# Division of the fourth-power work between ScalarE and VectorE in the attention phase

A Trainium2 kernel in raw Bass, reviewed for correctness before it was run.

## The reference

~~~python
import numpy as np
import jax
import jax.numpy as jnp
def _softmax(x, axis=-1):
    return jax.nn.softmax(x, axis=axis)
def _gelu(x):
    return jax.nn.gelu(x, approximate=True)
def _silu(x):
    return jax.nn.silu(x)
def _sigmoid(x):
    return jax.nn.sigmoid(x)
def _layernorm(x, axis=-1, eps=1e-05):
    m = jnp.mean(x, axis=axis, keepdims=True)
    v = jnp.var(x, axis=axis, keepdims=True)
    return (x - m) / jnp.sqrt(v + eps)
def _scatter_add(tgt, idx, src, axis=0):
    return tgt.at[idx].add(src)
def _segment_sum(src, seg, n):
    return jax.ops.segment_sum(src, seg, n)
kernel_name = 'mk_adaln_d1_jaxref_r4_21b4d1'
def setup_inputs(seed: int=0):
    np.random.seed(seed)
    _w = jnp.asarray
    def _L0_attn_setup():
        import jax, jax.numpy as jnp
        import numpy as np
        B, N, E, H = (1, 1024, 512, 16)
        D = E // H
        DEGREE = 4
        LN_EPS = 1e-05
        ROPE_BASE = 10000.0
        def rope_cos_sin(n, d):
            inv_freq = 1.0 / ROPE_BASE ** (jnp.arange(0, d, 2, dtype=jnp.float32) / d)
            t = jnp.arange(n, dtype=jnp.float32)[:, None] * inv_freq[None, :]
            return (jnp.cos(t), jnp.sin(t))
        def apply_rope(x, cos, sin):
            x1, x2 = jnp.split(x, 2, axis=-1)
            c = cos[None, :, None, :]
            s = sin[None, :, None, :]
            return jnp.concatenate([x1 * c - x2 * s, x1 * s + x2 * c], axis=-1)
        def layernorm(x, scale, bias, eps=LN_EPS):
            m = jnp.mean(x, axis=-1, keepdims=True)
            v = jnp.var(x, axis=-1, keepdims=True)
            return (x - m) * jax.lax.rsqrt(v + eps) * scale + bias
        def polynomial_attention(q, k, v, degree, is_causal):
            a = jnp.einsum('bhnd,bhmd->bhnm', q, k) ** degree
            if is_causal:
                a = jnp.tril(a)
            denom = jnp.sum(a, axis=-1, keepdims=True)
            return jnp.einsum('bhnm,bhmd->bhnd', a / denom, v)
        key = jax.random.key(seed)
        k0, k1, k2 = jax.random.split(key, 3)
        x = jax.random.normal(k0, (B, N, E), dtype=jnp.float32)
        w_qkv = jax.random.normal(k1, (E, 3 * E), dtype=jnp.float32) * (1.0 / np.sqrt(E))
        w_out = jax.random.normal(k2, (E, E), dtype=jnp.float32) * (1.0 / np.sqrt(E))
        ln_scale = jnp.ones((D,), dtype=jnp.float32)
        ln_bias = jnp.zeros((D,), dtype=jnp.float32)
        return {'x': x, 'w_qkv': w_qkv, 'w_out': w_out, 'ln_scale': ln_scale, 'ln_bias': ln_bias}
    _L0_attn_in = _L0_attn_setup()
    def _L0_ffn_setup():
        import jax, jax.numpy as jnp
        import numpy as np
        def _sparsify_2to4(h):
            B, S, I = h.shape
            g = h.reshape(B, S, I // 4, 4)
            a = jnp.abs(g)
            _, idx = jax.lax.top_k(a, 2)
            pos = jnp.arange(4)
            mask = (pos == idx[..., 0:1]) | (pos == idx[..., 1:2])
            return (g * mask.astype(g.dtype)).reshape(B, S, I)
        key = jax.random.key(seed)
        k1, k2, k3, k4 = jax.random.split(key, 4)
        B, S, H, I = (4, 512, 512, 2048)
        x = jax.random.normal(k1, (B, S, H), dtype=jnp.float32)
        w_gate = jax.random.normal(k2, (H, I), dtype=jnp.float32) / np.sqrt(H)
        w_up = jax.random.normal(k3, (H, I), dtype=jnp.float32) / np.sqrt(H)
        w_down = jax.random.normal(k4, (I, H), dtype=jnp.float32) / np.sqrt(I)
        return {'x': x, 'w_gate': w_gate, 'w_up': w_up, 'w_down': w_down}
    _L0_ffn_in = _L0_ffn_setup()
    _L0_c = _w((lambda *s: np.random.randn(*s).astype(np.float32) * 0.05)(1, 512))
    _L0_wmod = _w((lambda *s: np.random.randn(*s).astype(np.float32) * 0.05)(512, 6 * 512) * 512 ** (-0.5))
    _d = {'L0_attn_x': _L0_attn_in['x'], 'L0_attn_w_qkv': _L0_attn_in['w_qkv'], 'L0_attn_w_out': _L0_attn_in['w_out'], 'L0_attn_ln_scale': _L0_attn_in['ln_scale'], 'L0_attn_ln_bias': _L0_attn_in['ln_bias'], 'L0_ffn_w_gate': _L0_ffn_in['w_gate'], 'L0_ffn_w_up': _L0_ffn_in['w_up'], 'L0_ffn_w_down': _L0_ffn_in['w_down'], 'L0_c': _L0_c, 'L0_wmod': _L0_wmod}
    _x0 = _d['L0_attn_x']
    _d['L0_attn_x'] = jax.random.normal(jax.random.fold_in(jax.random.key(seed), 1), (1, 4096, 512), dtype=_x0.dtype)
    del _x0
    return _d
def reference(L0_attn_x, L0_attn_w_qkv, L0_attn_w_out, L0_attn_ln_scale, L0_attn_ln_bias, L0_ffn_w_gate, L0_ffn_w_up, L0_ffn_w_down, L0_c, L0_wmod):
    def _L0_attn_ref(x, w_qkv, w_out, ln_scale, ln_bias):
        import jax, jax.numpy as jnp
        import numpy as np
        B, N, E, H = (1, 1024, 512, 16)
        D = E // H
        DEGREE = 4
        LN_EPS = 1e-05
        ROPE_BASE = 10000.0
        def rope_cos_sin(n, d):
            inv_freq = 1.0 / ROPE_BASE ** (jnp.arange(0, d, 2, dtype=jnp.float32) / d)
            t = jnp.arange(n, dtype=jnp.float32)[:, None] * inv_freq[None, :]
            return (jnp.cos(t), jnp.sin(t))
        def apply_rope(x, cos, sin):
            x1, x2 = jnp.split(x, 2, axis=-1)
            c = cos[None, :, None, :]
            s = sin[None, :, None, :]
            return jnp.concatenate([x1 * c - x2 * s, x1 * s + x2 * c], axis=-1)
        def layernorm(x, scale, bias, eps=LN_EPS):
            m = jnp.mean(x, axis=-1, keepdims=True)
            v = jnp.var(x, axis=-1, keepdims=True)
            return (x - m) * jax.lax.rsqrt(v + eps) * scale + bias
        def polynomial_attention(q, k, v, degree, is_causal):
            a = jnp.einsum('bhnd,bhmd->bhnm', q, k) ** degree
            if is_causal:
                a = jnp.tril(a)
            denom = jnp.sum(a, axis=-1, keepdims=True)
            return jnp.einsum('bhnm,bhmd->bhnd', a / denom, v)
        b, n, e = x.shape
        proj = x @ w_qkv
        q, k, v = jnp.split(proj, 3, axis=-1)
        q = q.reshape(b, n, H, D)
        k = k.reshape(b, n, H, D)
        v = v.reshape(b, n, H, D)
        cos, sin = rope_cos_sin(n, D)
        q = apply_rope(q, cos, sin)
        k = apply_rope(k, cos, sin)
        q = q.transpose(0, 2, 1, 3)
        k = k.transpose(0, 2, 1, 3)
        v = v.transpose(0, 2, 1, 3)
        q = layernorm(q, ln_scale, ln_bias)
        k = layernorm(k, ln_scale, ln_bias)
        out = polynomial_attention(q, k, v, DEGREE, True)
        out = out.transpose(0, 2, 1, 3).reshape(b, n, e)
        out = out @ w_out
        return out
    def _L0_ffn_ref(x, w_gate, w_up, w_down):
        import jax, jax.numpy as jnp
        import numpy as np
        def _sparsify_2to4(h):
            B, S, I = h.shape
            g = h.reshape(B, S, I // 4, 4)
            a = jnp.abs(g)
            _, idx = jax.lax.top_k(a, 2)
            pos = jnp.arange(4)
            mask = (pos == idx[..., 0:1]) | (pos == idx[..., 1:2])
            return (g * mask.astype(g.dtype)).reshape(B, S, I)
        h = jax.nn.silu(jnp.einsum('bsh,hi->bsi', x, w_gate)) * jnp.einsum('bsh,hi->bsi', x, w_up)
        h_sparse = _sparsify_2to4(h)
        return jnp.einsum('bsi,ih->bsh', h_sparse, w_down)
    x = L0_attn_x
    mod = (_silu(L0_c) @ L0_wmod).reshape(L0_c.shape[0], 6, 1, -1)
    sa, ca, ga, sb, cb, gb = (mod[:, 0], mod[:, 1], mod[:, 2], mod[:, 3], mod[:, 4], mod[:, 5])
    ga = (2 * (ga >= 0) - 1) * jnp.maximum(jnp.abs(ga), 0.25)
    gb = (2 * (gb >= 0) - 1) * jnp.maximum(jnp.abs(gb), 0.25)
    h = _layernorm(x, axis=-1) * (1 + ca) + sa
    x = x + ga * _L0_attn_ref(h, L0_attn_w_qkv, L0_attn_w_out, L0_attn_ln_scale, L0_attn_ln_bias)
    h = _layernorm(x, axis=-1) * (1 + cb) + sb
    x = x + gb * _L0_ffn_ref(h, L0_ffn_w_gate, L0_ffn_w_up, L0_ffn_w_down)
    return x
_drawn_inputs = setup_inputs
def setup_inputs(seed=0):
    import zlib
    import numpy as np
    out = dict(_drawn_inputs(seed))
    spreads = {'L0_attn_ln_scale': (1.0, 0.6), 'L0_attn_ln_bias': (0.0, 2.0)}
    factors = {'L0_attn_w_qkv': 3.977, 'L0_attn_w_out': 3.865}
    for name, (base, spread) in spreads.items():
        noise = np.random.default_rng([zlib.crc32(name.encode()), seed]).standard_normal(out[name].shape)
        drawn = base * np.exp(spread * noise) if base else spread * noise
        out[name] = jnp.asarray(drawn.astype(out[name].dtype))
    for name, factor in factors.items():
        out[name] = (out[name] * factor).astype(out[name].dtype)
    return out
~~~

## The kernel before

This version passed the check below.

Parts that the change does not touch are left out, as marked.

~~~python
from contextlib import ExitStack
import numpy as np
import concourse.bass as bass
from concourse import mybir
F32 = mybir.dt.float32
F32R = mybir.dt.float32r
BF16 = mybir.dt.bfloat16
F16 = mybir.dt.float16
I32 = mybir.dt.int32
ALU = mybir.AluOpType
ACT = mybir.ActivationFunctionType
AX = mybir.AxisListType
RMAX = bass.bass_isa.ReduceOp.max
P = 128
N = 4096
E = 512
H = 16
D = E // H
INNER = 2048
KT = E // P
NB = N // P
CHUNK = 512
NCH = N // CHUNK
BPC = CHUNK // P
HPG = P // D
NG = H // HPG
EPS = 1e-5
Q_PARTS = (0, 0, 1, 1)
K_PARTS = (0, 1, 0, 1)
ROPE_BASE = 10000.0
def setup_phase(nc, keep, w_parts, ins):
    with ExitStack() as ctx:
        sb = lambda name, shape, dt=F32: ctx.enter_context(nc.sbuf_tensor(name, shape, dt))
        sem = lambda name: ctx.enter_context(nc.semaphore(name))
# ... lines 35 to 45 left out
        mod_ps = [ctx.enter_context(nc.psum_tensor(f"mod_ps{s}", [P, E], F32)) for s in range(6)]
# ... lines 47 to 129 left out
def projection_phase(nc, keep, w_parts, first_k, first_q, ins, qk_scr, v_scr):
    with ExitStack() as ctx:
        sb = lambda name, shape, dt=F32: ctx.enter_context(nc.sbuf_tensor(name, shape, dt))
        pb = lambda name, shape: ctx.enter_context(nc.psum_tensor(name, shape, F32))
        sem = lambda name: ctx.enter_context(nc.semaphore(name))
        ident, cols, eps = keep["ident"], keep["cols"], keep["eps"]
        QK = 2 * E
        QKH = 2 * H
        HALF = D // 2
        PRODUCTS = ((0, 0), (0, 1), (1, 0))
# ... lines 140 to 204 left out
        FIRST, PEELED, LAST = -2, 6, NB + 2
        def live(t):
            return not isinstance(t, int) or 0 <= t < NB
        def steps(eng, step):
            for s in range(FIRST, PEELED):
# ... lines 210 to 215 left out
        def wait(eng, s, value):
            if not isinstance(value, int) or value > 0:
                eng.wait_ge(s, value)
        def dmas(t, par):
# ... lines 220 to 299 left out
                    wait(dve, rot_ready, t)
                    table = rope[odd]
                    dve.tensor_tensor(rot_cos[:, :, :], qk_ps[odd][:, :, :],
                                      table[:, 0:1, :].broadcast_to([P, QKH, D]), ALU.mult)
                    dve.tensor_tensor(rot_sin[:, :, 0:HALF], qk_ps[odd][:, :, HALF:D],
                                      table[:, 1:2, 0:HALF].broadcast_to([P, QKH, HALF]), ALU.mult)
                    dve.tensor_tensor(rot_sin[:, :, HALF:D], qk_ps[odd][:, :, 0:HALF],
                                      table[:, 1:2, HALF:D].broadcast_to([P, QKH, HALF]), ALU.mult).then_inc(parts_ready, 1)
                if live(s + 1):
                    t = s + 1
                    wait(dve, hT_ready, t + 1)
                    wait(dve, v_summed, t - 1)
                    dve.tensor_copy(hT_parts[odd][0][:, :, :], hT[:, :, :]).then_inc(hT_rounded, 1)
                if live(s - 2):
                    t = s - 2
                    wait(dve, csq_ready, t + 1)
                    dve.tensor_reduce(hvar[:, :], csq[:, :, :], AX.X, ALU.add).then_inc(hvar_ready, 1)
                if live(s + 2):
                    t = s + 2
                    wait(dve, x_loaded[par], dmas(t, par) + 16)
                    wait(dve, xrstd_done, t)
                    dve.bn_stats(x_stats[:, :], x_in[par][:, :]).then_inc(xstat_done, 1)
                    wait(dve, xstat_done, t * 2 + 1)
                if live(s - 3):
                    t = s - 3
                    wait(dve, qkT_ready, t + 1)
                    wait(dve, round_stored[odd], dmas(t, odd))
                    dve.tensor_copy(qk_round[odd][:, :, :].rearrange("p c n -> p (c n)"), qkT[:, :]).then_inc(round_ready, 1)
                if live(s + 2):
                    wait(dve, xn_ready, s + 2)
                    dve.sem_inc(aggregate_open, 1)
                    dve.bn_aggr(x_mv[:, :], x_stats[:, :]).then_inc(xstat_done, 1)
                if live(s - 2):
                    t = s - 2
                    wait(dve, hstd_ready, t + 1)
                    dve.reciprocal(hrstd[:, :], hstd[:, :]).then_inc(hrstd_ready, 1)
                if live(s + 2):
                    t = s + 2
                    wait(dve, xstd_done, t + 1)
                    dve.reciprocal(x_rstd[:, :], x_std[:, :]).then_inc(xrstd_done, 1)
                if live(s - 2):
                    t = s - 2
                    wait(dve, hrstd_ready, t + 1)
                    wait(dve, turned, t)
                    dve.tensor_tensor(qkn[:, :, :], cent[par][:, :, :],
                                      hrstd[:, :].unsqueeze(2).broadcast_to([P, QKH, D]), ALU.mult).then_inc(qkn_ready, 1)
                if live(s + 2):
                    t = s + 2
                    wait(dve, xrstd_done, t + 1)
                    wait(dve, xT_ready, t - 1)
                    dve.tensor_scalar(xn[par][:, :], x_in[par][:, :], x_mv[:, 0:1], x_rstd[:, :],
                                      ALU.subtract, ALU.mult).then_inc(xn_ready, 1)
                if live(s - 1):
                    t = s - 1
                    wait(dve, rot_ready, t + 1)
                    dve.tensor_reduce(hsum[:, :], rot[:, :, :], AX.X, ALU.add).then_inc(hsum_done, 1)
                    wait(dve, hsum_done, t + 1)
                    wait(dve, cent_ready, t)
                    dve.tensor_scalar(hmean[:, :], hsum[:, :], 1.0 / D, None, ALU.mult).then_inc(hmean_ready, 1)
            steps(dve, step)
        @block.scalar
        def _(act):
            def step(s, par):
                odd = 1 - par
                if live(s + 1):
                    t = s + 1
                    wait(act, xT_ready, t + 1)
                    wait(act, hT_split, t)
                    for k in range(KT):
                        op = act.activation(hT[:, k, :], xT_ps[:, k, :], ACT.Identity, bias=cols[:, 0, k:k + 1],
                                            scale=cols[:, 1, k:k + 1])
                    op.then_inc(hT_ready, 1)
                if live(s - 2):
                    t = s - 2
                    wait(act, cent_ready, t + 1)
                    wait(act, hvar_ready, t)
                    act.activation(csq[:, :, :], cent[par][:, :, :], ACT.Square).then_inc(csq_ready, 1)
                if live(s - 3):
                    t = s - 3
                    wait(act, turned, t + 1)
                    wait(act, round_ready, t)
                    wait(act, rest_ready, t)
                    act.activation(qkT[:, :], qkT_ps[:, :], ACT.Identity, bias=keep["qk_bias"][:, :],
                                   scale=keep["qk_scale"][:, :]).then_inc(qkT_ready, 1)
                if live(s - 1):
                    t = s - 1
                    wait(act, v_summed, t + 1)
                    wait(act, v_stored[odd], dmas(t, odd))
                    act.activation(v_out[odd][:, :], v_ps[:, :], ACT.Copy).then_inc(v_ready, 1)
                if live(s - 2):
                    t = s - 2
                    wait(act, hvar_ready, t + 1)
                    act.activation(hstd[:, :], hvar[:, :], ACT.Sqrt, bias=eps[:, :], scale=1.0 / D).then_inc(hstd_ready, 1)
                if live(s + 2):
                    t = s + 2
                    wait(act, xstat_done, t * 2 + 2)
                    act.activation(x_std[:, :], x_mv[:, 1:2], ACT.Sqrt, bias=eps[:, :]).then_inc(xstd_done, 1)
            steps(act, step)
        @block.gpsimd
        def _(pool):
            def step(s, par):
                odd = 1 - par
                if live(s - 1):
                    t = s - 1
                    wait(pool, parts_ready, t + 1)
                    wait(pool, hsum_done, t)
                    wait(pool, cent_ready, t)
                    pool.tensor_tensor(rot[:, :, :], rot_cos[:, :, :], rot_sin[:, :, :], ALU.add).then_inc(rot_ready, 1)
                if live(s + 1):
                    t = s + 1
                    wait(pool, hT_rounded, t + 1)
                    wait(pool, v_summed, t - 1)
                    pool.tensor_tensor(hT_parts[odd][1][:, :, :], hT[:, :, :], hT_parts[odd][0][:, :, :].bitcast(F32),
                                       ALU.subtract).then_inc(hT_split, 1)
                if live(s - 3):
                    t = s - 3
                    wait(pool, round_ready, t + 1)
                    wait(pool, rest_stored[odd], dmas(t, odd))
                    pool.tensor_tensor(qk_rest[odd][:, :, :].rearrange("p c n -> p (c n)"), qkT[:, :],
                                       qk_round[odd][:, :, :].rearrange("p c n -> p (c n)").bitcast(F32),
                                       ALU.subtract).then_inc(rest_ready, 1)
                if live(s - 1):
                    t = s - 1
                    wait(pool, hmean_ready, t + 1)
                    wait(pool, qkn_ready, t - 1)
                    wait(pool, csq_ready, t - 1)
                    pool.tensor_tensor(cent[odd][:, :, :], rot[:, :, :],
                                       hmean[:, :].unsqueeze(2).broadcast_to([P, QKH, D]), ALU.subtract).then_inc(cent_ready, 1)
            steps(pool, step)
def attention_phase(nc, keep, first_k, first_q, ins, qk_scr, v_scr, att_scr):
    with ExitStack() as ctx:
        sb = lambda name, shape, dt=F32: ctx.enter_context(nc.sbuf_tensor(name, shape, dt))
        sem = lambda name: ctx.enter_context(nc.semaphore(name))
        QBUF, SQBUF, POWBUF, SUMBUF, LAG = 2, 4, 12, 4, 5
        SCOREBUF = 3
        WEIGH_LAG = 2
        SUM_LAG = 2
        PAIR = 2
        HALVES = HPG // PAIR
        PIECES = 4
        PIECE = CHUNK // PIECES
        APART = 3
        k_stack = [first_k] + [sb(f"k_stack{c}", [P, HPG, CHUNK], F32R) for c in range(1, NCH)]
        v_grp = sb("v_grp", [P, NB, P])
        q_stack = [first_q] + [sb(f"q_stack{i}", [P, HPG, CHUNK], F32R) for i in range(1, QBUF)]
        squares = [sb(f"squares{i}", [P, PAIR, CHUNK]) for i in range(SQBUF)]
        powers = [sb(f"powers{i}", [P, PAIR, CHUNK]) for i in range(POWBUF)]
        sums = [sb(f"sums{i}", [P, PAIR, CHUNK]) for i in range(SUMBUF)]
        ones = sb("ones", [P, D])
        inv_den = sb("inv_den", [P, CHUNK])
        att = [sb(f"att{i}", [P, CHUNK]) for i in range(2)]
        weights = keep["feed"][:, :].rearrange("p (k e) -> p k e", k=KT)
        first_att = keep["feed"][:, :].rearrange("p (g n) -> p g n", g=NG)
        piece_max = sb("piece_max", [P, 3, NG * PIECES])
        own_max = sb("own_max", [P, 6])
        num = sb("num", [P, CHUNK])
        den = sb("den", [P, CHUNK])
        score_ps = [ctx.enter_context(nc.psum_tensor(f"score_ps{i}", [P, PAIR, CHUNK], F32)) for i in range(SCOREBUF)]
        num_ps = ctx.enter_context(nc.psum_tensor("num_ps", [P, CHUNK], F32))
        den_ps = ctx.enter_context(nc.psum_tensor("den_ps", [P, CHUNK], F32))
        k_loaded = [sem(f"k_loaded{c}") for c in range(NCH)]
        v_loaded = [sem(f"v_loaded{c}") for c in range(NCH)]
        q_loaded = [sem(f"q_loaded{i}") for i in range(QBUF)]
        kv_free = sem("kv_free")
        q_free = sem("q_free")
        ones_ready = sem("ones_ready")
        scores_ready = sem("scores_ready")
        squares_ready = sem("squares_ready")
        masked_ready = sem("masked_ready")
        select_open = sem("select_open")
        dma_open = sem("dma_open")
        load_open = sem("load_open")
        dve_powers = sem("dve_powers")
        act_powers = sem("act_powers")
        step_used = sem("step_used")
        sums_ready = sem("sums_ready")
        sums_used = sem("sums_used")
        inverse_ready = sem("inverse_ready")
        totals_taken = sem("totals_taken")
        att_ready = sem("att_ready")
        att_stored = [sem(f"att_stored{i}") for i in range(2)]
        weights_loaded = sem("weights_loaded")
        surveyed = sem("surveyed")
        own_ready = sem("own_ready")
        sizes_ready = sem("sizes_ready")
        first_att_loaded = sem("first_att_loaded")
        steps = [(j, i) for j in range(NCH) for i in range(BPC * (j + 1))]
        S = len(steps)
        U = HALVES * S
        diagonals = [u for u in range(U) if steps[u // HALVES][1] >= BPC * steps[u // HALVES][0]]
        chunk_end = [max(st for st in range(S) if steps[st][0] == j) for j in range(NCH)]
        last_use = {max(st for st in range(S) if steps[st][1] == BPC * c + BPC - 1): c for c in range(NCH)}
        pair_starts = [st for st, (j, i) in enumerate(steps) if i < BPC * j and i % 2 == 0 and (2 * j - 1 - i // 2) % 4 != 0]
        adds = [(st, half) for st in pair_starts for half in range(HALVES)]
        summed = {HALVES * (st + second) + half: n for n, (st, half) in enumerate(adds) for second in range(2)}
        by_act = [u for u in range(U) if u not in diagonals and u % 8 == 7]
        by_dve = [u for u in range(U) if u not in by_act]
        AP, DP, A = len(by_act), len(by_dve), len(adds)
        def den_items(s):
            direct = [("powers", s - WEIGH_LAG)] if s >= WEIGH_LAG and HALVES * (s - WEIGH_LAG) not in summed else []
            return direct + [("sum", st) for st in pair_starts if st + 1 + WEIGH_LAG + SUM_LAG == s]
        den_order = [[item for s in range(S + WEIGH_LAG) for item in den_items(s) if steps[item[1]][0] == j] for j in range(NCH)]
        def first_query(u):
            j, i = steps[u // HALVES]
            return max(0, i - BPC * j) * P
        def up_to(members, u):
            return sum(m <= u for m in members)
        def wait(eng, s, value):
            if not isinstance(value, int) or value > 0:
                eng.wait_ge(s, value)
        def wait_powers(eng, g, u):
            if u in by_act:
                wait(eng, act_powers, g * AP + up_to(by_act, u))
            else:
                wait(eng, dve_powers, g * DP + (up_to(by_dve, u) if u >= 0 else u + 1))
        def wait_powers_free(eng, g, u):
            wait(eng, step_used, g * S + (u - POWBUF + HALVES) // HALVES)
            if u - POWBUF in summed:
                wait(eng, sums_ready, g * A + (summed[u - POWBUF] + 1))
        def groups(eng, group):
            group(0)
            with eng.Fori(1, NG) as g:
                group(g)
        def is_first(g):
            return isinstance(g, int) and g == 0
        k_src = qk_scr[:, E:2 * E, :].rearrange("a (g h d) n -> a g d h n", g=NG, h=HPG)
        q_src = qk_scr[:, 0:E, :].rearrange("a (g h d) n -> a g d h n", g=NG, h=HPG)
        v_src = v_scr.rearrange("(t p) (g e) -> g p t e", p=P, g=NG)
        att_dst = att_scr.rearrange("(g p) n -> g p n", g=NG)
        quarters = [ins[w].rearrange("(k p) (g n) -> g p k n", p=P, g=NG) for w in ("w_gate", "w_up")]
        quarters.append(ins["w_down"].rearrange("(g k p) n -> g p k n", p=P, g=NG))
        SURVEY_AT = (90, 150, 210)
        w_out = keep["w_out"][:, :].rearrange("p (k e) -> p k e", k=KT)
        block = ctx.enter_context(nc.Block())
        @block.sync
        def _(sp):
            def group(g):
                for c in range(NCH):
                    wait(sp, kv_free, g * NCH + (c + 1 - NCH))
                    sp.sem_inc(load_open, 1)
                    there = is_first(g) and c == 0
                    for a, part in enumerate(K_PARTS):
                        if not there:
                            sp.dma_start(k_stack[c][a * D:(a + 1) * D, :, :].bitcast(F32),
                                         k_src[part, g, :, :, c * CHUNK:(c + 1) * CHUNK]).then_inc(k_loaded[c], 16)
                    wait(sp, q_free, g * NCH + (c + 1 - QBUF))
                    sp.sem_inc(load_open, 1)
                    for a, part in enumerate(Q_PARTS):
                        if not there:
                            sp.dma_start(q_stack[c % QBUF][a * D:(a + 1) * D, :, :].bitcast(F32),
                                         q_src[part, g, :, :, c * CHUNK:(c + 1) * CHUNK]).then_inc(q_loaded[c % QBUF], 16)
                    sp.dma_start(v_grp[:, c * BPC:(c + 1) * BPC, :],
                                 v_src[g, :, c * BPC:(c + 1) * BPC, :]).then_inc(v_loaded[c], 16)
            groups(sp, group)
            sp.wait_ge(att_stored[0], ((NG - 1) * (NCH // 2) + 1) * 16)
            sp.wait_ge(surveyed, 3 * PIECES * NG)
            sp.dma_start(first_att, att_scr.rearrange("(g p) n -> p g n", p=P)[:, :, 0:CHUNK]).then_inc(first_att_loaded, 16)
            sp.wait_ge(first_att_loaded, 16)
        @block.tensor
        def _(pe):
            pe.wait_ge(ones_ready, 1)
            def scores(g, u):
                st, half = u // HALVES, u % HALVES
                j, i = steps[st]
                n0 = first_query(u)
                if i == 0 and half == 0:
                    before = 1 if j % QBUF == 0 else 0
                    wait(pe, q_loaded[j % QBUF], (g * (NCH // QBUF) + (j // QBUF + 1 - before)) * (16 * len(Q_PARTS)))
                if i == BPC * j and half == 0:
                    wait(pe, k_loaded[j], (g + (1 if j > 0 else 0)) * (16 * len(K_PARTS)))
                wait(pe, squares_ready, g * U + (u - SCOREBUF + 1))
                for h in range(PAIR):
                    hh = half * PAIR + h
                    mm = pe.matmul(score_ps[u % SCOREBUF][:, h, n0:], k_stack[i // BPC][:, hh, i % BPC * P:(i % BPC + 1) * P],
                                   q_stack[j % QBUF][:, hh, n0:], start=True, stop=True)
                    before = st - WEIGH_LAG - 1
                    if half == 0 and h == 0 and (before in last_use or before + S in last_use and not is_first(g)):
                        mm.then_inc(kv_free, 1)
                mm.then_inc(scores_ready, 1)
            def numerators(g, st):
                j, i = steps[st]
                n0 = first_query(HALVES * st)
                if i == 0:
                    wait(pe, totals_taken, g * NCH + j)
                if i == BPC * j:
                    pe.wait_ge(v_loaded[j], (g + 1) * 16)
                for half in range(HALVES):
                    u = HALVES * st + half
                    wait_powers(pe, g, u)
                    for h in range(PAIR):
                        hh = half * PAIR + h
                        mm = pe.matmul(num_ps[hh * D:(hh + 1) * D, n0:], v_grp[:, i, hh * D:(hh + 1) * D],
                                       powers[u % POWBUF][:, h, n0:], start=(i == 0), stop=(st == chunk_end[j]))
                        if hh == 0 and st in chunk_end:
                            mm.then_inc(q_free, 1)
                if HALVES * st in summed:
                    mm.then_inc(step_used, 1)
            def denominators(g, item):
                kind, st = item
                j = steps[st][0]
                n0 = first_query(HALVES * st)
                for hh in range(HPG):
                    half, h = hh // PAIR, hh % PAIR
                    if kind == "powers":
                        src = powers[(HALVES * st + half) % POWBUF]
                    else:
                        n = adds.index((st, half))
                        src = sums[n % SUMBUF]
                        if h == 0:
                            pe.wait_ge(sums_ready, g * A + (n + 1))
                    mm = pe.matmul(den_ps[hh * D:(hh + 1) * D, n0:], ones[:, :], src[:, h, n0:],
                                   start=(item == den_order[j][0]), stop=(item == den_order[j][-1]))
                    if kind == "sum" and h == PAIR - 1:
                        mm.then_inc(sums_used, 1)
                if kind == "powers":
                    mm.then_inc(step_used, 1)
            def group(g):
                for s in range(S):
                    of, turn = (g, s) if s >= WEIGH_LAG else (g - 1, s + S)
                    begun = s >= WEIGH_LAG or not is_first(g)
                    scores(g, HALVES * s)
                    scores(g, HALVES * s + 1)
                    if begun:
                        numerators(of, turn - WEIGH_LAG)
                        for item in den_items(turn):
                            denominators(of, item)
            groups(pe, group)
            for turn in range(S, S + WEIGH_LAG):
                numerators(NG - 1, turn - WEIGH_LAG)
                for item in den_items(turn):
                    denominators(NG - 1, item)
        @block.scalar
        def _(act):
            def take_totals(g, j):
                wait(act, step_used, g * S + (chunk_end[j] + 1))
                wait(act, att_ready, g * NCH + j)
                act.activation(num[:, :], num_ps[:, :], ACT.Copy)
                act.activation(den[:, :], den_ps[:, :], ACT.Copy).then_inc(totals_taken, 1)
            def group(g):
                for u in range(U):
                    n0 = first_query(u)
                    act.wait_ge(scores_ready, g * U + (u + 1))
                    wait_powers(act, g, u - SQBUF)
                    act.activation(squares[u % SQBUF][:, :, n0:], score_ps[u % SCOREBUF][:, :, n0:], ACT.Square).then_inc(squares_ready, 1)
                    if u - 1 in by_act:
                        m = u - 1
                        act.wait_ge(squares_ready, g * U + (m + 1))
                        wait_powers_free(act, g, m)
                        act.activation(powers[m % POWBUF][:, :, :], squares[m % SQBUF][:, :, :], ACT.Square).then_inc(act_powers, 1)
                    for j in range(NCH):
                        at = HALVES * (chunk_end[j] + 1 + WEIGH_LAG) - 1
                        if u == at:
                            take_totals(g, j)
                        if u == at - U and not is_first(g):
                            take_totals(g - 1, j)
            groups(act, group)
            take_totals(NG - 1, NCH - 1)
        @block.gpsimd
        def _(pool):
            def select(g, u):
                n0 = first_query(u)
                pool.wait_ge(squares_ready, g * U + (u + 1))
                pool.sem_inc(select_open, 1)
                corner = squares[u % SQBUF][:, :, n0:n0 + P]
                pool.affine_select(out=corner, in_=corner, compare_op=ALU.is_ge, fill=0.0, base=0,
                                   pattern=[[0, PAIR], [1, P]], channel_multiplier=-1).then_inc(masked_ready, 1)
            def add(g, n):
                st, half = adds[n]
                u = HALVES * st + half
                wait(pool, sums_used, g * A + (n - SUMBUF + 1))
                wait_powers(pool, g, u)
                wait_powers(pool, g, u + HALVES)
                pool.tensor_tensor(sums[n % SUMBUF][:, :, :], powers[u % POWBUF][:, :, :],
                                   powers[(u + HALVES) % POWBUF][:, :, :], ALU.add).then_inc(sums_ready, 1)
            def store(g, j):
                pool.wait_ge(att_ready, g * NCH + (j + 1))
                pool.sem_inc(dma_open, 1)
                pool.dma_start(att_dst[g, :, j * CHUNK:(j + 1) * CHUNK], att[j % 2][:, :]).then_inc(att_stored[j % 2], 16)
            def store_before(g, j):
                if not is_first(g):
                    store(g - 1, j)
            def load_weights(g, t):
                wait(pool, surveyed, (g * 3 + t) * PIECES)
                pool.sem_inc(dma_open, 1)
                pool.dma_start(weights[:, :, :], quarters[t][g]).then_inc(weights_loaded, 16)
            events = [(u, select, u) for u in diagonals]
            events += [(HALVES * (adds[n][0] + 1) + adds[n][1] + 0.5, add, n) for n in range(A)]
            stores = [HALVES * chunk_end[j] + LAG + APART * PIECES + 4.5 for j in range(NCH)]
            events += [(at, store, j) if at < U else (at - U, store_before, j) for j, at in enumerate(stores)]
            events += [(at - 20.5, load_weights, t) for t, at in enumerate(SURVEY_AT)]
            events.sort(key=lambda event: event[0])
# ... lines 691 to 700 left out
        def _(dve):
# ... lines 702 to 718 left out
            def group(g):
                for u in range(U):
                    n0 = first_query(u)
                    if u in by_dve:
                        if u in diagonals:
                            dve.wait_ge(masked_ready, g * len(diagonals) + (diagonals.index(u) + 1))
                        else:
                            dve.wait_ge(squares_ready, g * U + (u + 1))
# ... lines 727 to 729 left out
                    for j in range(NCH):
                        after = u - (HALVES * chunk_end[j] + HALVES + LAG)
                        if after % APART == 0 and 0 <= after // APART < PIECES:
                            normalise(g, j, after // APART)
                        if 0 <= after + U < PIECES and not is_first(g):
                            normalise(g - 1, j, after + U)
                    for t, at in enumerate(SURVEY_AT):
# ... lines 737 to 746 left out
def mlp_phase(nc, keep, ins, att_scr, out):
    with ExitStack() as ctx:
        sb = lambda name, shape, dt=F32: ctx.enter_context(nc.sbuf_tensor(name, shape, dt))
        sem = lambda name: ctx.enter_context(nc.semaphore(name))
        ident, cols, eps, sizes = keep["ident"], keep["cols"], keep["eps"], keep["sizes"]
        PL = 4
        IC = INNER // (PL * P)
        KI = INNER // P
        PARTS = 2
        HALF = KT // 2
        FIRST_BANKS = (2, 3)
        LAST_BANKS = (0, 1)
        BANKS = FIRST_BANKS + LAST_BANKS
        PRODUCTS = ((0, 0), (0, 1), (1, 0))
        PPC = IC * PL
        TINY = 2.0 ** -30
        EXPONENT = 0x7F800000
# ... lines 764 to 794 left out
        ring = [ctx.enter_context(nc.psum_tensor(f"ring{i}", [P, E], F32)) for i in range(4)]
        y_ps = [ctx.enter_context(nc.psum_tensor(f"y_ps{i}", [P, E], F32)) for i in range(BPC)]
# ... lines 797 to 835 left out
        FIRST_STAGES = [(kind, 0, h) for kind in ("gate", "up") for h in range(2)]
        SLICE_STAGES = [[(kind, i + 1, h) for kind in ("gate", "up") for h in range(2) if i + 1 < IC] +
                        [("down", i, h) for h in range(2)] for i in range(IC)]
        STAGES = FIRST_STAGES + [stage for stages in SLICE_STAGES for stage in stages]
        BEFORE = 2
        SRC = {"gate": gate_v, "up": up_v, "down": down_v}
# ... lines 842 to 853 left out
        def wait(eng, s, value):
            if not isinstance(value, int) or value > 0:
                eng.wait_ge(s, value)
        def dmas(c, par):
# ... lines 858 to 860 left out
        def _(sp):
            def load(c, par):
                if not (isinstance(c, int) and c == 0):
                    wait(sp, xT_ready, c * KT)
                    sp.dma_start(att, att_v[c]).then_inc(att_loaded, 16)
# ... lines 866 to 868 left out
            def chunk(c, par):
                if not (isinstance(c, int) and c == 0):
                    wait(sp, out_ready, c * BPC)
                    sp.dma_start(out_v[c - 1], x_mid[1 - par][:, :, :]).then_inc(out_stored[1 - par], 16)
                if not last(c):
                    load(c + 1, 1 - par)
            chunks(sp, chunk)
# ... lines 876 to 887 left out
        def _(pe):
# ... lines 889 to 905 left out
            def gate_up(c, par, n):
# ... lines 907 to 910 left out
                if n == 0:
                    wait(pe, hT_ready, (c + 1) * KT)
                if n in (2 * PL + 3, 2 * PL + 4) and not last(c):
                    wait(pe, mid_ready, (c + 1) * BPC + 2 * (n - 2 * PL - 2))
                elif n == 3 * PL + 3 and not last(c):
                    wait(pe, turned_ready, (c + 1) * KT + 2)
                else:
# ... lines 918 to 946 left out
            def chunk(c, par):
                for i in range(IC):
                    for a in range(PL - 1):
                        gate_up(c, par, i * PL + a)
                    if i == 2 and not last(c):
                        project(c + 1, FIRST_BANKS)
                    if i == 3 and not last(c):
                        turn(c + 1, FIRST_BANKS)
                    if i > 0:
                        down(c, i - 1)
                    elif not (isinstance(c, int) and c == 0):
                        down(c - 1, IC - 1)
                    if i == 2 and not last(c):
                        project(c + 1, LAST_BANKS)
                    if i == 3 and not last(c):
                        turn(c + 1, LAST_BANKS)
                    gate_up(c, par, i * PL + PL - 1)
# ... lines 964 to 966 left out
        def _(act):
# ... lines 968 to 1000 left out
            SCALE_STEPS = 13
# ... lines 1002 to 1005 left out
            def chunk(c, par):
                for i in range(IC):
                    for a in range(PL):
# ... lines 1009 to 1014 left out
                        if a == 0 and i > 0:
                            kept_parts(c, i - 1)
                        elif a == 0 and not (isinstance(c, int) and c == 0):
                            kept_parts(c - 1, IC - 1)
                        if isinstance(c, int) and c == 0:
                            for n in staged_with(i, a):
                                high(n)
                        if a == PL - 2 and i == 2 and not last(c):
                            deviation(c + 1)
            chunks(act, chunk)
            kept_parts(NCH - 1, IC - 1)
        @block.vector
        def _(dve):
# ... lines 1028 to 1032 left out
            ROOT_E = float(E) ** 0.5
# ... lines 1034 to 1155 left out
            def chunk(c, par):
                for i in range(IC):
                    hidden(c, i, 0)
                    if i > 0:
                        select(c, i - 1)
                    elif not (isinstance(c, int) and c == 0):
                        select(c - 1, IC - 1)
                    split_weights(c, i, 0)
# ... lines 1164 to 1167 left out
                    split_weights(c, i, 2)
                    if i == 0 and not (isinstance(c, int) and c == 0):
                        add(c - 1, 1 - par)
                    if i == 2 and not last(c):
                        norm(c + 1, 1 - par)
                    if i == 3 and not last(c):
                        modulate(c + 1, 1 - par)
                    hidden(c, i, 3)
# ... lines 1176 to 1179 left out
def adaln_kernel(nc, ins, out):
    qk_scr = nc.dram_tensor("qk_scr", [2, 2 * E, N], F32).ap()
    v_scr = nc.dram_tensor("v_scr", [N, E], F32).ap()
    att_scr = nc.dram_tensor("att_scr", [E, N], F32).ap()
    with ExitStack() as ctx:
        sb = lambda name, shape: ctx.enter_context(nc.sbuf_tensor(name, shape, F32))
# ... lines 1186 to 1197 left out
        with ExitStack() as stacks:
            first_k = stacks.enter_context(nc.sbuf_tensor("first_k", [P, HPG, CHUNK], F32R))
            first_q = stacks.enter_context(nc.sbuf_tensor("first_q", [P, HPG, CHUNK], F32R))
            with ExitStack() as parts:
                w_parts = [parts.enter_context(nc.sbuf_tensor(f"wqkv_{part}", [P, KT, 3 * E], F32R)) for part in ("round", "rest")]
# ... lines 1203 to 1206 left out
_INS = {
# ... lines 1208 to 1217 left out
def kernel(**inputs):
# ... lines 1219 to 1223 left out
    ins = {name[3:]: nc.dram_tensor(name, a.shape, mybir.dt.from_np(a.dtype), kind="ExternalInput").ap()
           for name, a in arrays.items()}
    out = nc.dram_tensor("out", (1, N, E), F32, kind="ExternalOutput").ap()
# ... lines 1227 to 1230 left out
~~~

## The change

The attention phase raises scores to the fourth power in two squarings. ScalarE makes the first, and the second is shared between VectorE and ScalarE through the lists `by_act` and `by_dve`. The change moves one more unit near the end of each head group, unit 285, from VectorE to ScalarE to even out the load at the tail. The counts `AP` and `DP` are derived from the lists and follow the move.

~~~diff
--- before.py
+++ after.py
@@ -491,9 +491,9 @@
         last_use = {max(st for st in range(S) if steps[st][1] == BPC * c + BPC - 1): c for c in range(NCH)}
         pair_starts = [st for st, (j, i) in enumerate(steps) if i < BPC * j and i % 2 == 0 and (2 * j - 1 - i // 2) % 4 != 0]
         adds = [(st, half) for st in pair_starts for half in range(HALVES)]
         summed = {HALVES * (st + second) + half: n for n, (st, half) in enumerate(adds) for second in range(2)}
-        by_act = [u for u in range(U) if u not in diagonals and u % 8 == 7]
+        by_act = [u for u in range(U) if u not in diagonals and u % 8 == 7 or u == 285]
         by_dve = [u for u in range(U) if u not in by_act]
         AP, DP, A = len(by_act), len(by_dve), len(adds)
         def den_items(s):
             direct = [("powers", s - WEIGH_LAG)] if s >= WEIGH_LAG and HALVES * (s - WEIGH_LAG) not in summed else []
~~~

## The check

The check is the build for the chip, then a run in the instruction-level simulator with its race detector on. The run must end, and the outputs must be finite and agree with the reference within bounds. The ways it can end:

A. it passes
B. a data race: two accesses to the same memory (SBUF, PSUM or DRAM) that nothing orders, a PSUM bank conflict among them
C. a semaphore race: a wait that different increments can meet, or an increment or clear that is not ordered with a wait and can change what the wait sees
D. deadlock or hang: instructions wait on each other for ever, whether the build finds the cycle, the simulator stops, or the run times out
E. NaN or inf turns up in an output or on the way
F. wrong values: finite, but they differ from the reference by more than the check allows
G. a read of memory that was never written or still holds another tile's data, or an access out of bounds
H. the build refuses the kernel: no space, an operand or instruction that the hardware rules do not allow, or a check of the builder such as low-precision accumulation
I. the chip stops the program with an error

## The review, before the run

**Which unit moves.** `S` is 4·(1+…+8) = 144 steps, `HALVES` is 2 and `U` is 288. Unit 285 is step 142, half 1. Chunk 7 starts at step 112, so j = 7 and i = 30. Since 30 ≥ `BPC * j` = 28, the unit is in `diagonals`, and `first_query` gives n0 = 256. `and` binds tighter than `or`, so `u not in diagonals` does not filter 285. Until now `by_act` held no diagonal unit. `AP` goes from 28 to 29 and `DP` from 260 to 259.

**squares[1], Pool select against the ScalarE read.** This place deserves the least trust.
- GpSimd still runs `select` for 285. It waits for `squares_ready` ≥ g·288+286, then rewrites columns 256:384 of `squares[1]` in place and increments `masked_ready`.
- VectorE waits for that on diagonal units: `dve.wait_ge(masked_ready, ...)`. For 285 that wait disappears, because it sits under `if u in by_dve`.
- The ScalarE path waits only for `act.wait_ge(squares_ready, g * U + (m + 1))` and `wait_powers_free`. It then reads `squares[m % SQBUF][:, :, :]`, corner included.

A transitive order could still rescue this, so each wait that ScalarE passes before the read was traced:
- At u = 286, `wait_powers(act, g, 282)` reaches only unit 282's mask.
- `scores_ready` ≥ g·288+287 comes after `numerators` of step 140, which covers units 280 and 281.
- `wait_powers_free` needs `step_used` ≥ g·144+137 and the add that contains unit 273. Both are older.

None follows the select of 285. VectorE's wait at 286 covers that select, but ScalarE does not wait on VectorE's 286 before its read. Pool's write and ScalarE's read of the same bytes are therefore unordered, already at g = 0. The Trainium skill's architecture overview says that engines are independent processors ordered only by semaphores.

If the read wins, future keys stay unmasked for queries 3840–3967 in two heads of the group. That would be the value symptom of the same race.

**Group wrap.** `wait_powers` uses `u + 1` for negative u, which assumes that the last four units all belong to VectorE. The tail of `by_dve` is now 283, 284, 286, 287, with counts 256, 257, 258, 259.
- At g = 1, u = 0, the wait is 259−3 = 256. That is unit 283, although `squares[0]` was last read for unit 284. ScalarE may overwrite it while VectorE reads.
- At u = 1, the wait is 257, which is unit 284. Nothing orders the new write of `squares[1]` against the Pool select of 285.
- u = 2 and u = 3 still come out right.

This is a second set of unordered accesses, later than the first.

**powers[9].** The prior occupant is unit 273, and the `step_used` and `sums_ready` waits cover it. TensorE waits on `act_powers` at (g+1)·29 for unit 285, which is consistent. The next writer, unit 9 of the next group, waits for g·144−1 steps, which includes step 142. Safe.

**Columns 0:256.** ScalarE reads the full tile, while unit 285 wrote only 256:512. Unit 281 has n0 = 0 and wrote the rest. Its mask is ordered through `wait_powers(act, g, 281)`. The matmuls read only from `n0:`. This is neither an unwritten read nor a source of NaN.

**Semaphore counts.** `act_powers` and `dve_powers` each have one incrementing engine, and the waits are cumulative. Skipping one `masked_ready` wait leaves the other indices valid. No new shared increment appears.

**Deadlock.** ScalarE's new waits at 286 concern its own square of 285 and steps up to 137. TensorE reaches `scores` 286 only after `numerators` of step 140, and the add containing 273 precedes the tail selects in Pool's order. No cycle.

**Build, shapes and PSUM.** It is the same `activation` form on the same kind of SBUF tiles as the other `by_act` units, with no new storage. No PSUM access moves apart from timing.

Chances: A 3%, B 91%, C 1%, D 1%, E 0.5%, F 2.5%, G 0.5%, H 0.4%, I 0.1%.
Forecast: B

## The result

The version failed with a data race.

~~~text
RaceCondition: Single-core race (core 0)
READ(squares1) without proper synchronization with prior op WRITE(squares1) which is Pool instruction #289, but this READ is only synchronized with Pool instructions through #286.
Prior Instruction I-11882 :  PL TensorScalarAffineSelect out=[dt.float32@squares1_set+256:[[1024, 128], [512, 2], [1, 128]]] in=[R[Pool_zero], dt.float32@squares1_set+256:[[1024, 128], [512, 2], [1, 128]]] base=0 pattern=[[0, 2], [1, 128]] channel_multiplier=-1 compare_op=AluOpType.is_ge fill_value=nan  update:S[masked_ready]++1
Current Instruction I-9030 : ACT Activation wait:S[sums_ready]>=80 out=[dt.float32@powers9_set:[[1024, 128], [1, 1024]]] in=[dt.float32@squares1_set:[[1024, 128], [1, 1024]], 0, 1, 0] func=ActivationFunctionType.Square  update:S[act_powers]++1
~~~

## The repair

A later version passed the same check. Against the failing version:

~~~diff
--- before.py
+++ after.py
@@ -483,22 +483,22 @@
         own_ready = sem("own_ready")
         sizes_ready = sem("sizes_ready")
         first_att_loaded = sem("first_att_loaded")
         steps = [(j, i) for j in range(NCH) for i in range(BPC * (j + 1))]
         S = len(steps)
         U = HALVES * S
         diagonals = [u for u in range(U) if steps[u // HALVES][1] >= BPC * steps[u // HALVES][0]]
         chunk_end = [max(st for st in range(S) if steps[st][0] == j) for j in range(NCH)]
         last_use = {max(st for st in range(S) if steps[st][1] == BPC * c + BPC - 1): c for c in range(NCH)}
-        pair_starts = [st for st, (j, i) in enumerate(steps) if i < BPC * j and i % 2 == 0 and (2 * j - 1 - i // 2) % 4 != 0]
+        pair_starts = [st for st, (j, i) in enumerate(steps) if i < BPC * j and i % 2 == 0 and (2 * j - 1 - i // 2) % 4 not in (0, 2) or j == 8]
         adds = [(st, half) for st in pair_starts for half in range(HALVES)]
         summed = {HALVES * (st + second) + half: n for n, (st, half) in enumerate(adds) for second in range(2)}
-        by_act = [u for u in range(U) if u not in diagonals and u % 8 == 7 or u == 285]
+        by_act = [u for u in range(U) if u not in diagonals and u % 8 == 7]
         by_dve = [u for u in range(U) if u not in by_act]
         AP, DP, A = len(by_act), len(by_dve), len(adds)
         def den_items(s):
             direct = [("powers", s - WEIGH_LAG)] if s >= WEIGH_LAG and HALVES * (s - WEIGH_LAG) not in summed else []
             return direct + [("sum", st) for st in pair_starts if st + 1 + WEIGH_LAG + SUM_LAG == s]
         den_order = [[item for s in range(S + WEIGH_LAG) for item in den_items(s) if steps[item[1]][0] == j] for j in range(NCH)]
         def first_query(u):
             j, i = steps[u // HALVES]
             return max(0, i - BPC * j) * P
~~~

## Why

**Fault.** The cause is the appended clause in `by_act = [u for u in range(U) if u not in diagonals and u % 8 == 7 or u == 285]`. `and` binds first, so `u == 285` escapes the `u not in diagonals` filter. Unit 285 is step 142, with j = 7, i = 30 and n0 = 256. It is a diagonal unit.

A diagonal unit has three accesses to its square. ScalarE writes it, GpSimd's `select` masks a corner in place, and an engine squares it into `powers`. On VectorE the third access is guarded by `dve.wait_ge(masked_ready, ...)`. The ScalarE path has only `act.wait_ge(squares_ready, g * U + (m + 1))` and `wait_powers_free(act, g, m)`. Neither covers the mask of 285.

**Matching the message.**
- The reader takes all of `squares1` into `powers9`. The other `by_act` units have u % 8 = 7 and use `squares[3]`. Only 285 gives 285 % 4 = 1 and 285 % 12 = 9.
- The wait shown is `S[sums_ready]>=80`. The old `pair_starts` has 1+3+4+6+7+9+10 = 40 entries, so A = 80. Unit 273, the earlier occupant of `powers[9]`, belongs to the last add, n = 79. A threshold of 80 therefore places the read in group 0.
- The writer is the select on `squares1` at offset 256 with two runs of 128. That is the corner of 285.
- Before the read, at u = 286, ScalarE passes `wait_powers(act, g, 282)`, which carries the mask of 282. Selects 283, 284 and 285 remain. The gap from #286 to #289 fits if each select counts as one instruction. The message does not state its numbering.

**Second effect.** `wait_powers` with negative u assumes that the last four units of a group are VectorE's. With 285 removed, the waits at units 0 and 1 of the next group fall one short. This is derived from the code. The run stopped earlier and does not show it.

**Repair.** Restoring `by_act` without `or u == 285` removes the fault. Every diagonal unit is again read by VectorE after `masked_ready`, and the last four units are again all VectorE's. This is a cure, because the unordered access no longer exists. It withdraws the move rather than synchronising it.

The `pair_starts` line has nothing to do with the race. It drops more pairs from GpSimd's sums: A falls to 56. Its `or j == 8` never holds, since j runs from 0 to 7. It adds no order between the select of 285 and the ScalarE read, and unit 273 stays in a pair. The kernel before is the failing version with the `by_act` line alone restored, and it passed the check, so that line is enough by itself. The failing `by_act` with the new `pair_starts` was not run.

Keeping 285 on ScalarE would need a `masked_ready` wait, or another wait that covers the select of 285, before its second squaring, and a correct wrap in `wait_powers` (not run).

**Not settled.** Nothing shows which side wins in time or whether the values would be wrong. The message prints `fill_value=nan` where the code has `fill=0.0`. Nothing shown explains that, and the ordering does not depend on it.

## On a chip

The hazard would exist on the chip too: the Trainium skill's "Trainium Architecture — The Big Picture" says that engines run in parallel, are ordered only by semaphores, and that unsynchronised access to the same memory is a real hazard. By the code, a ScalarE read ahead of GpSimd's mask would leave future keys unmasked for part of chunk 7 in two heads of the group. Nothing shown measures how often that would happen.

## The review in hindsight

The review was right in letter, buffer and engine pair. The deciding step was to compute that unit 285 is step 142 with i = 30, hence in `diagonals`, and to see that the `masked_ready` wait sits under `if u in by_dve`.

It did not stop at the missing wait. It followed the waits that ScalarE passes at u = 286 before the read and found that the order "reaches only unit 282's mask". The tool's gap of three Pool instructions agrees with that count, and its `sums_ready` threshold of 80 is the add containing unit 273 that the review named as too old to help.

The second finding, the shortfall at the group wrap, is consistent with the code but was not reached by the run. No real flaw shows in the reasoning.

## What to carry to other kernels

When work moves from one engine to another, list every wait that the old engine made for it and look for each one on the new engine's path. Derived counts can all stay consistent while a guard is lost. Check also the formulas that assume which items sit at the end of a list, such as a wrap into the next group. When a clause is added to a filter with `or`, work out which earlier conditions it bypasses.
